# A change to a kernel

A Trainium2 kernel in raw Bass. Each change is traced through the code before it is run; then its result is given, and at the end why.

## The inputs

From the reference program:

~~~python
kernel_name = 'mk_perceiver_d1_seqx_r2_73cd9f'
~~~

The reference program's inputs, by name, type and shape:

~~~text
x: float32 [64, 32, 512]
ctx_1024: float32 [64, 257, 512]
mask_BxS2_if0: int32 [64, 257]
L0_xattn_Wk: float32 [512, 512]
L0_xattn_bk: float32 [512]
L0_xattn_Wv: float32 [512, 512]
L0_xattn_bv: float32 [512]
L0_xattn_Wq: float32 [512, 512]
L0_xattn_bq: float32 [512]
L0_xattn_Woff: float32 [80, 512]
L0_xattn_boff: float32 [80]
L0_xattn_Wo: float32 [512, 512]
L0_xattn_bo: float32 [512]
L0_attn_Wq: float32 [512, 512]
L0_attn_Wk: float32 [512, 512]
L0_attn_Wv: float32 [512, 512]
L0_attn_Wlr: float32 [512, 32]
L0_attn_Wo: float32 [512, 512]
L0_attn_conv_q: float32 [512, 4]
L0_attn_conv_k: float32 [512, 4]
L0_attn_conv_v: float32 [512, 4]
L0_attn_W_in_init: float32 [1, 4, 16, 32]
L0_attn_W_out_init: float32 [1, 4, 16, 32]
L0_ffn_gate_w: float32 [8, 512]
L0_ffn_expert_w: float32 [8, 512, 512]
~~~

## The kernel

This version passes the check below. Parts that the changes do not touch are left out, as marked.

~~~python
from contextlib import ExitStack
import numpy as np
import concourse.bass as bass
from concourse import mybir
F32 = mybir.dt.float32
I32 = mybir.dt.int32
ALU = mybir.AluOpType
ACT = mybir.ActivationFunctionType
AX = mybir.AxisListType.X
P = 128
B, L, D = 64, 32, 512
M = 257
H, HD = 16, 32
NK = 5
KC = D // P
HQ = P // HD
BG = 8
NG = B // BG
GT = BG * L
TT = GT // P
C = 16
DI = 4
E = 8
TAIL, HEAD = 8, 36
W = TAIL + HEAD
PAIRS = BG // 2
TILES = B * L // P
SLOTS = (B * L + E * (P - 1)) // P
EPS = 1e-5
NEG = -1e30
ATT_SCALE = float(HD) ** -0.5
MAGIC = 12582912.0
CI, CNEG, CBM, CHM, CCA, CMC = 0, P, 2 * P, 3 * P, 4 * P, 5 * P
CREF = CMC + M
CQ = CREF + 2 * NK
CONE = CQ + 1
CORD = CONE + 1
CTRI = CORD + E
CIOTA = CTRI + P
CROW = CIOTA + P
CN = CROW + TILES
def shape_constants():
# ... lines 43 to 52 left out
    c[:, CMC:CMC + M] = ((np.arange(M) - TAIL) % M)[None, :]
    left = -NK // 2
    c[:, CREF:CREF + 2 * NK] = np.tile(np.arange(left, NK + left), 2)[None, :]
    c[:, CQ] = p % L
# ... lines 57 to 61 left out
    c[:, CROW:CROW + TILES] = (tile // TT * P + p[:, None]) * TT + tile % TT - B * L
    return c
class Count:
    def __init__(self, sem, per=1, base=None):
        self.sem, self.per = sem, per
        self.base = (32 if per == 16 else per + 1) if base is None else base
    def at(self, i, j):
        return i * self.per + j + self.base
class Round:
    def __init__(self, i, p):
        self.i, self.p, self.r = i, p, 2 * i + p
    def next(self):
        return Round(self.i + self.p, 1 - self.p)
    def prev(self):
        return Round(self.i + self.p - 1, 1 - self.p)
def rounds(eng, n, emit, start=0):
    first, p = start // 2, start % 2
    pairs = (n - start - 1) // 2
    with eng.Fori(first, first + pairs) as i:
        emit(Round(i, p), False)
        emit(Round(i, p).next(), False)
    for r in range(start + 2 * pairs, n):
        emit(Round(r // 2, r % 2), r == n - 1)
def runs(t, ahead):
    return not isinstance(t.r, int) or t.r + ahead < NG
class Chain:
    def __init__(self, eng, count, i, settle=None):
        self.eng, self.count, self.i, self.n, self.settle = eng, count, i, 0, settle
    def link(self, instruction):
        self.n += 1
        instruction.then_inc(self.count.sem, 1)
        self.eng.wait_ge(self.count.sem, self.count.at(self.i, self.n))
        if self.settle:
            self.settle(self.eng)
    def close(self):
        assert self.n == self.count.per, (self.n, self.count.per)
def bc(ap, axis, n):
    shape = list(ap.shape)
    return ap.unsqueeze(axis).broadcast_to(shape[:axis] + [n] + shape[axis:])
# ... lines 101 to 103 left out
def layer_norm(nc, m, chain, x, h, stats, mv, rstd, var, std, tiles):
    for t in range(tiles):
        chain.link(nc.vector.bn_stats(stats[:, t, :], x[:, t, :]))
    m.settle(chain.eng)
    for t in range(tiles):
        last = nc.vector.bn_aggr(mv[:, t, :], stats[:, t, :])
    last.then_inc(var.sem, 1)
    chain.eng.wait_ge(std.sem, std.at(chain.i, 1))
    chain.link(nc.vector.reciprocal(rstd[:, 0:tiles], rstd[:, 0:tiles]))
    last = None
    for t in range(tiles):
        last = nc.vector.tensor_scalar(h[:, t, :], x[:, t, :], mv[:, t, 0:1], rstd[:, t:t + 1],
                                       ALU.subtract, ALU.mult)
    return last
LN_LINKS = TT + 1
# ... lines 119 to 138 left out
        sem, value = self.full(i, names[0])
# ... lines 140 to 145 left out
        sem, value = self.used(i, read[0])
# ... lines 147 to 152 left out
        last = max(x for x in range(len(self.names)) if x % self.banks == n)
        sem, value = self.used(i, self.names[last])
        return sem, value - self.read[self.reader[self.names[last]]].per
class Mem:
# ... lines 157 to 159 left out
    def sb(self, name, shape, dt=F32):
        return self.ctx.enter_context(self.nc.sbuf_tensor(f"{self.tag}_{name}", shape, dt))
    def ps(self, name, shape, dt=F32):
        return self.ctx.enter_context(self.nc.psum_tensor(f"{self.tag}_psum_{name}", shape, dt))
    def count(self, name, per=1, base=None):
        self.counts.append(Count(self.ctx.enter_context(self.nc.semaphore(f"{self.tag}_sem_{name}")), per, base))
        return self.counts[-1]
    def start(self, eng):
        for c in self.counts:
            if c.base:
                eng.sem_inc(c.sem, c.base)
    def settle(self, eng):
        if self.passed is None:
            self.passed = self.ctx.enter_context(self.nc.semaphore(f"{self.tag}_sem_passed"))
        eng.sem_inc(self.passed, 1)
def project_phase(nc, a, k):
    with ExitStack() as ctx:
        m = Mem(nc, ctx, "pj")
        xs = [m.sb(f"x{p}", [P, TT, D]) for p in range(2)]
        h = m.sb("h", [P, TT, D])
        hT = [m.sb(f"hT{p}", [P, KC, GT]) for p in range(2)]
        QT = [m.sb(f"QT{p}", [P, KC, GT]) for p in range(2)]
        off = m.sb("off", [P, TT, H * NK])
        stats, mv, rstd = m.sb("st", [P, TT, 6]), m.sb("mv", [P, TT, 2]), m.sb("rs", [P, TT])
        Wq, bq = m.sb("Wq", [P, KC, D]), m.sb("bq", [P, KC])
        Woff, boff = m.sb("Woff", [P, KC, H * NK]), m.sb("boff", [P, H * NK])
# ... lines 186 to 192 stand in the diff
        x_in = [m.count(f"x_in{p}", 16) for p in range(2)]
        q_out = [m.count(f"q_out{p}", 16) for p in range(2)]
        w_in, wq_in = m.count("w_in"), m.count("wq_in")
# ... lines 196 to 204 stand in the diff
        @block.sync
        def _(sp):
            def load(t):
                sp.wait_ge(h_done.sem, h_done.at(t.r - 1, 0))
                sp.dma_start(xs[t.p][:], a["x_tok"][bass.ds(t.r, 1)].rearrange("o t p d -> (o p) t d")).then_inc(x_in[t.p].sem, 16)
            load(Round(0, 0))
            sp.dma_start(k["const"][:], a["const"]).then_inc(w_in.sem, 16)
            load(Round(0, 1))
            sp.dma_start(Wq[:], a["xWq"]).then_inc(wq_in.sem, 16)
            sp.dma_start(bq[:], a["xbq"]).then_inc(wq_in.sem, 16)
            sp.dma_start(Woff[:], a["xWoff"]).then_inc(wq_in.sem, 16)
            sp.dma_start(boff[:], a["xboff"].partition_broadcast(P)).then_inc(wq_in.sem, 16)
            sp.dma_start(mask_i[:], a["mask"]).then_inc(wq_in.sem, 16)
            rounds(sp, NG, lambda t, last: load(t), 2)
            for name, w in k["weights"].items():
                src = a[name].partition_broadcast(P) if len(a[name].shape) == 1 else a[name]
                sp.dma_start(w[:], src).then_inc(w_in.sem, 16)
            sp.wait_ge(w_in.sem, w_in.at(0, 16 * (1 + len(k["weights"]))))
# ... lines 223 to 228 stand in the diff
                chain = Chain(dve, link, t.r)
# ... lines 230 to 246 stand in the diff
                pairs = bass.ds(t.r * PAIRS, PAIRS)
# ... lines 248 to 278 stand in the diff
            step = Chain(dve, plink, 0)
            step.link(nc.vector.tensor_copy(mask_f[:], mask_i[:]))
            step.link(nc.vector.tensor_scalar(mask_f[:], mask_f[:], -1.0, 1.0, ALU.mult, ALU.add))
            step.link(nc.vector.tensor_reduce(length[:], mask_f[:], AX, ALU.add))
            nc.vector.tensor_scalar_add(length[:], length[:], -1.0).then_inc(len_in.sem, 1)
            dve.wait_ge(len_ps.sem, len_ps.at(0, 1))
            step.link(nc.vector.tensor_copy(length_all[:, 0, :], ps_l[:, 0:B]))
            step.link(nc.vector.reciprocal(length_all[:, 1, :], length_all[:, 0, :]))
            for j, full in enumerate(span):
                pairs = bc(length_all[:, j, :], 2, NK).rearrange("p (u v) k -> p u v k", v=2)
# ... lines 289 to 295 stand in the diff
            nc.vector.tensor_copy(k["flag"], ps_l[0:1, 256:257]).then_inc(flag_done.sem, 1)
        @block.tensor
        def _(pe):
            def transposes(t):
                pe.wait_ge(h_done.sem, h_done.at(t.r, 1))
                pe.wait_ge(hT_done.sem, hT_done.at(t.r, 0))
                for j in range(TT):
                    for c in range(KC):
                        last = nc.tensor.transpose(ps_t[:, j, c * P:(c + 1) * P], h[:, j, c * P:(c + 1) * P], k["ident"])
                last.then_inc(tr_done.sem, 1)
            def group(t, last):
                pe.wait_ge(hT_done.sem, hT_done.at(t.r, TT))
                pe.wait_ge(qT_done.sem, qT_done.at(t.r, 0))
                for e in range(KC):
                    for c in range(KC):
                        mm = nc.tensor.matmul(ps_q[:, e, :], Wq[:, c, e * P:(e + 1) * P], hT[t.p][:, c, :],
                                              start=(c == 0), stop=(c == KC - 1))
                mm.then_inc(q_done.sem, 1)
# ... lines 314 to 320 stand in the diff
                                              start=(c == 0), stop=(c == KC - 1))
                mm.then_inc(o_done.sem, 1)
            pe.wait_ge(w_in.sem, w_in.at(0, 16))
            transposes(Round(0, 0))
            pe.wait_ge(wq_in.sem, wq_in.at(0, 5 * 16))
            pe.wait_ge(len_in.sem, len_in.at(0, 1))
            nc.tensor.matmul(ps_l[:, 0:B], length[:].broadcast_to([B, P]), k["const"][0:B, CI:CI + B],
                             start=True, stop=True).then_inc(len_ps.sem, 1)
            rounds(pe, NG, group)
            pe.wait_ge(bad_done.sem, bad_done.at(NG, 1))
            nc.tensor.matmul(ps_l[0:1, 256:257], bad[:, NG:NG + 1], k["ones"], start=True, stop=True).then_inc(bad_ps.sem, 1)
        @block.scalar
        def _(act):
            def deviation(t):
                act_deviation(nc, act, t.r, mv, rstd[:], var, std)
            def turned(t):
                act.wait_ge(tr_done.sem, tr_done.at(t.r, 1))
                act.wait_ge(q_done.sem, q_done.at(t.r - 1, 0))
                for j in range(TT):
                    nc.scalar.activation(hT[t.p][:, :, j * P:(j + 1) * P], ps_t[:, j, :].rearrange("p (c n) -> p c n", c=KC),
                                         ACT.Copy).then_inc(hT_done.sem, 1)
            def group(t, last):
                act.wait_ge(q_done.sem, q_done.at(t.r, 1))
                act.wait_ge(q_out[t.p].sem, q_out[t.p].at(t.i, 0))
                act.wait_ge(o_done.sem, o_done.at(t.r - 1, 0))
                for e in range(KC):
                    nc.scalar.activation(QT[t.p][:, e, :], ps_q[:, e, :], ACT.Identity,
                                         bias=bq[:, e:e + 1]).then_inc(qT_done.sem, 1)
                if not last:
                    turned(t.next())
                if runs(t, 2):
                    deviation(t.next().next())
                act.wait_ge(qT_done.sem, qT_done.at(t.r, KC))
                act.dma_start(a["q_scr"][bass.ds(t.r, 1)].rearrange("o p k t -> (o p) k t"), QT[t.p][:]).then_inc(q_out[t.p].sem, 16)
            deviation(Round(0, 0))
            turned(Round(0, 0))
            deviation(Round(0, 1))
            act.wait_ge(wq_in.sem, wq_in.at(0, 5 * 16))
            rounds(act, NG, group)
            for q in q_out:
                act.wait_ge(q.sem, q.at(NG // 2, 0))
class Interpolation:
    def __init__(self, m, nu, wr, ring, stride):
        self.nu, self.wr = nu, wr
        self.tent = [m.sb(f"tent{r}", [P, nu * NK, wr]) for r in range(ring)]
        self.prod = m.sb("prod", [P, nu * NK, wr])
        self.wtent = m.sb("wtent", [P, nu * NK, wr])
        self.A = m.sb("A", [P, nu, stride])
        self.s = m.sb("s", [P, nu, NK])
        self.e = m.sb("e", [P, nu, NK])
        self.top, self.tot = m.sb("top", [P, nu]), m.sb("tot", [P, nu])
    def pool_difference(self, nc, r, rows, ix):
        return nc.gpsimd.tensor_tensor(self.tent[r][:], bc(rows, 1, self.nu * NK), bc(ix, 2, self.wr), ALU.subtract)
# ... lines 374 to 377 left out
    def dve_scores(self, nc, chain, r, S):
        v = "p (u k) m -> p u k m"
        chain.link(nc.vector.tensor_tensor(self.prod[:].rearrange(v, k=NK), self.tent[r][:].rearrange(v, k=NK),
                                           bc(S, 2, NK), ALU.mult))
        chain.link(nc.vector.tensor_reduce(self.s[:].rearrange("p u k -> p (u k)"), self.prod[:], AX, ALU.add))
        chain.link(nc.vector.tensor_reduce(self.top[:], self.s[:], AX, ALU.max))
        return nc.vector.tensor_tensor(self.s[:], self.s[:], bc(self.top[:], 2, NK), ALU.subtract)
    def act_exp(self, nc):
        return nc.scalar.activation(self.e[:], self.s[:], ACT.Exp, scale=0.5 * ATT_SCALE)
    def dve_softmax(self, nc, chain):
        chain.link(nc.vector.tensor_reduce(self.tot[:], self.e[:], AX, ALU.add))
        chain.link(nc.vector.reciprocal(self.tot[:], self.tot[:]))
        return nc.vector.scalar_tensor_tensor(self.e[:], self.e[:], 0.5, bc(self.tot[:], 2, NK), ALU.mult, ALU.mult)
    def weigh(self, eng, r):
        return eng.tensor_tensor(self.wtent[:], self.tent[r][:], bc(self.e[:].rearrange("p u k -> p (u k)"), 2, self.wr),
                                 ALU.mult)
    def dve_sum(self, nc):
        return nc.vector.tensor_reduce(self.A[:, :, 0:self.wr], self.wtent[:].rearrange("p (u k) m -> p u m k", k=NK), AX, ALU.add)
    def dve_weights(self, nc, chain, r):
        chain.link(self.dve_softmax(nc, chain))
        chain.link(self.weigh(nc.vector, r))
        return self.dve_sum(nc)
    DVE_LINKS = 3 + 4
def attend_window_phase(nc, a, k):
    U = 2 * KC
    with ExitStack() as ctx:
# ... lines 404 to 408 left out
        KT, V = [m.sb(f"K{p}", [P, KC, BG, W]) for p in two], [m.sb(f"V{p}", [P, PAIRS, D]) for p in two]
# ... lines 410 to 413 left out
        ps_at, ps_av = m.ps("at", [P, KC, P]), m.ps("av", [P, 2, KC, P])
        c_in = m.count("c_in", 16)
        q_in = [m.count(f"q_in{p}", 16 * HQ) for p in two]
# ... lines 417 to 419 left out
        v_ps, v_cp = m.count("v_ps", PAIRS), m.count("v_cp", PAIRS)
        s_ps = m.count("s_ps", PAIRS)
        diff, ab, tent = m.count("diff", PAIRS), m.count("ab", PAIRS), m.count("tent", PAIRS)
        sc_done, ex_done = m.count("sc", PAIRS), m.count("ex", PAIRS)
        wt_done, wp_done = m.count("wt", PAIRS), m.count("wp", PAIRS)
        A_done, at_ps, at_cp = m.count("A", PAIRS), m.count("at_ps", PAIRS), m.count("at_cp", PAIRS)
        av_ps, av_cp = m.count("av_ps", PAIRS), m.count("av_cp", PAIRS)
        av_ps.base = 2 * PAIRS + 1
        link, xlink = m.count("link", 3), m.count("xlink", 2)
        block = ctx.enter_context(nc.Block())
        @block.sync
        def _(sp):
            def load(t, last=False):
                sp.wait_ge(cw_done.sem, cw_done.at(t.r, 0))
                sp.dma_start(craw[:], a["ctx"][bass.ds(t.r, 1), :, :, 0:W * BG].rearrange("o p c w -> (o p) c w")).then_inc(c_in.sem, 16)
# ... lines 435 to 437 left out
                for hq in range(HQ):
                    rows = slice(hq * HD, (hq + 1) * HD)
                    sp.dma_start(Qblk[t.p][rows, :, :, hq * L:(hq + 1) * L],
                                 a["q_scr"][bass.ds(t.r, 1), rows].rearrange("o p k (b q) -> (o p) k b q", q=L)
                                 ).then_inc(q_in[t.p].sem, 16)
            load(Round(0, 0))
            rounds(sp, NG, load, 1)
        @block.gpsimd
        def _(pool):
# ... lines 447 to 450 left out
            def reorder(t):
                pool.wait_ge(c_in.sem, c_in.at(t.r, 16))
                pool.wait_ge(v_ps.sem, v_ps.at(t.r - 1, 0))
                m.settle(pool)
                nc.gpsimd.tensor_copy(cw[t.p][:, :, :, 0:W], craw[:].rearrange("p c (m b) -> p c b m", b=BG)).then_inc(cw_done.sem, 1)
            def difference(t, j):
                pool.wait_ge(wp_done.sem, wp_done.at(t.r, j - 1))
                ix = k["ix"][:, bass.ds(t.r * PAIRS + j, 1)].rearrange("p u g v k -> p (u g v k)")
                ip.pool_difference(nc, j % 2, k["const"][:, CMC:CMC + W], ix).then_inc(diff.sem, 1)
            def group(t, last):
                for j in range(PAIRS):
                    pool.wait_ge(wt_done.sem, wt_done.at(t.r, j + 1))
                    pool.wait_ge(A_done.sem, A_done.at(t.r, j))
                    m.settle(pool)
                    ip.weigh(nc.gpsimd, j % 2).then_inc(wp_done.sem, 1)
                    if j + 2 < PAIRS:
                        difference(t, j + 2)
                    elif not last:
                        difference(t.next(), j + 2 - PAIRS)
                    if j == 0 and not last:
                        reorder(t.next())
            difference(Round(0, 0), 0)
            difference(Round(0, 0), 1)
            rounds(pool, NG, group)
        @block.vector
        def _(dve):
            def values(t, j):
                dve.wait_ge(v_ps.sem, v_ps.at(t.r, j + 1))
                dve.wait_ge(av_ps.sem, av_ps.at(t.r - 1, j + 1 - PAIRS))
                nc.vector.tensor_tensor(V[t.p][:, j, :], ps_kv[:, j % 2, :], bv[:], ALU.add).then_inc(v_cp.sem, 1)
            def scores(t, j):
# ... lines 482 to 484 left out
                ip.dve_scores(nc, Chain(dve, link, t.r * PAIRS + j), j % 2, S).then_inc(sc_done.sem, 1)
            def group(t, last):
                for j in range(PAIRS):
                    dve.wait_ge(ex_done.sem, ex_done.at(t.r, j + 1))
                    ip.dve_softmax(nc, Chain(dve, xlink, t.r * PAIRS + j)).then_inc(wt_done.sem, 1)
                    if j + 1 < PAIRS:
                        scores(t, j + 1)
                    elif not last:
                        scores(t.next(), 0)
                    for v in ((1, 2), (3,), (), ())[j]:
                        values(t, v)
                    if j == PAIRS - 1 and not last:
                        values(t.next(), 0)
                    dve.wait_ge(wp_done.sem, wp_done.at(t.r, j + 1))
                    dve.wait_ge(at_ps.sem, at_ps.at(t.r, j))
                    ip.dve_sum(nc).then_inc(A_done.sem, 1)
# ... lines 501 to 503 left out
            values(Round(0, 0), 0)
            scores(Round(0, 0), 0)
            rounds(dve, NG, group)
        @block.tensor
        def _(pe):
# ... lines 509 to 515 left out
            def values(t, j):
# ... lines 517 to 520 left out
                for c in range(KC):
                    rows = cw[t.p][:, c, 2 * j:2 * j + 2, :].rearrange("p b m -> p (b m)")
                    mm = nc.tensor.matmul(ps_kv[:, j % 2, :], rows, Wv[:, c, :], start=(c == 0), stop=(c == KC - 1))
                mm.then_inc(v_ps.sem, 1)
            def scores(t, j):
                if j == 0:
                    pe.wait_ge(q_in[t.p].sem, q_in[t.p].at(t.i, 16 * HQ))
# ... lines 528 to 541 left out
            def context(t, j):
# ... lines 543 to 545 left out
                for u in range(U):
                    b, g = u % 2, u // 2
                    rows = slice(b * 64, b * 64 + W)
                    mm = nc.tensor.matmul(ps_av[:, b, g, :], V[t.p][rows, j, g * P:(g + 1) * P], AT[rows, g, :],
                                          start=True, stop=True)
                mm.then_inc(av_ps.sem, 1)
            def group(t, last):
                n = t.next()
                for j in range(PAIRS):
                    turn(t, j)
                    if j + 2 < PAIRS:
                        scores(t, j + 2)
                    elif not last:
                        scores(n, j + 2 - PAIRS)
                    context(t, j)
                    if not last:
                        if j == 0:
                            pe.wait_ge(cw_done.sem, cw_done.at(n.r, 1))
                        for e in (2 * j, 2 * j + 1):
                            keys(n, e) if e < KC else values(n, e - KC)
            pe.wait_ge(zero.sem, zero.at(0, 5))
            first = Round(0, 0)
# ... lines 568 to 576 left out
            rounds(pe, NG, group)
        @block.scalar
        def _(act):
# ... lines 580 to 593 left out
            def group(t, last):
                n = t.next()
                for j in range(PAIRS):
                    if j in (1, 2) and not last:
                        keys(n, 2 * j - 2)
                        keys(n, 2 * j - 1)
                    act.wait_ge(at_ps.sem, at_ps.at(t.r, j + 1))
                    act.wait_ge(av_ps.sem, av_ps.at(t.r, j))
                    nc.scalar.activation(AT[:], ps_at[:], ACT.Copy).then_inc(at_cp.sem, 1)
                    if j + 2 < PAIRS:
                        weights(t, j + 2)
                    elif not last:
                        weights(n, j + 2 - PAIRS)
                    act.wait_ge(av_ps.sem, av_ps.at(t.r, j + 1))
                    if j == 0:
                        act.wait_ge(c_out[t.p].sem, c_out[t.p].at(t.i, 0))
                    for hq in range(HQ):
                        rows = slice(hq * HD, (hq + 1) * HD)
                        mm = nc.scalar.activation(
                            cT[t.p][rows].rearrange("p c (q b) -> p b c q", b=BG)[:, 2 * j:2 * j + 2],
                            ps_av[rows, :, :, hq * L:(hq + 1) * L], ACT.Copy)
                    mm.then_inc(av_cp.sem, 1)
                    if j + 3 < PAIRS:
                        tents(t, j + 3)
                    elif not last:
                        tents(n, j + 3 - PAIRS)
                act.wait_ge(av_cp.sem, av_cp.at(t.r, PAIRS))
                act.dma_start(a["c_scr"][bass.ds(t.r, 1)].rearrange("o p k t -> (o p) k t"), cT[t.p][:]).then_inc(c_out[t.p].sem, 16)
            for e in range(KC):
                keys(Round(0, 0), e)
            tents(Round(0, 0), 0)
            tents(Round(0, 0), 1)
            weights(Round(0, 0), 0)
            weights(Round(0, 0), 1)
            tents(Round(0, 0), 2)
            rounds(act, NG, group)
            for c in c_out:
                act.wait_ge(c.sem, c.at(NG // 2, 0))
def attend_all_phase(nc, a, k):
    MT = [(0, P), (P, P), (2 * P, M - 2 * P)]
    with ExitStack() as ctx:
        m = Mem(nc, ctx, "aa")
        craw, cb = m.sb("craw", [P, KC, M * BG]), m.sb("cb", [P, KC, M])
        Q, Qblk = m.sb("Q", [P, KC, GT]), m.sb("Qb", [P, KC, P])
        KT, V = m.sb("K", [P, KC, M]), m.sb("V", [P, len(MT), D])
        AT, cT = m.sb("AT", [P, len(MT), P]), m.sb("cT", [P, KC, GT])
        Wk, Wv, bk, bv = (k["weights"][n] for n in ("xWk", "xWv", "xbk", "xbv"))
        ip = Interpolation(m, 1, M, 1, M)
# ... lines 642 to 648 left out
        link, plink = m.count("link", KC * ip.DVE_LINKS), m.count("plink", HQ)
        block = ctx.enter_context(nc.Block())
        @block.sync
        def _(sp):
            with sp.Fori(0, NG) as i:
                sp.wait_ge(av_cp.sem, av_cp.at(i * BG, 0))
                sp.dma_start(craw[:], a["ctx"][bass.ds(i, 1)].rearrange("o p c w -> (o p) c w")).then_inc(c_in.sem, 16)
                sp.dma_start(Q[:], a["q_scr"][bass.ds(i, 1)].rearrange("o p k t -> (o p) k t")).then_inc(q_in.sem, 16)
                sp.wait_ge(av_cp.sem, av_cp.at(i * BG + BG, 0))
                sp.dma_start(a["c_scr"][bass.ds(i, 1)].rearrange("o p k t -> (o p) k t"), cT[:]).then_inc(c_out.sem, 16)
            sp.wait_ge(c_out.sem, c_out.at(NG, 0))
        @block.gpsimd
        def _(pool):
# ... lines 662 to 664 left out
            with pool.Fori(0, NG) as i:
                pool.wait_ge(q_in.sem, q_in.at(i, 16))
                m.settle(pool)
                with pool.Fori(0, PAIRS) as u:
                    for v in range(2):
                        r = i * BG + u * 2 + v
                        pool.wait_ge(s_ps.sem, s_ps.at(r, 0))
                        m.settle(pool)
                        steps = Chain(pool, plink, r, m.settle)
                        for hq in range(HQ):
                            rows = slice(hq * HD, hq * HD + HD)
                            steps.link(nc.gpsimd.tensor_copy(Qblk[rows, :, hq * L:(hq + 1) * L],
                                                             Q[rows, :, bass.ds(u * 2 * L + v * L, L)]))
                        pool.sem_inc(qb_done.sem, 1)
                        for g in range(KC):
                            pool.wait_ge(A_done.sem, A_done.at(r, g))
                            ix = k["ix"][:, bass.ds(i * PAIRS + u, 1), g, v, :].rearrange("p b k -> p (b k)")
                            ip.pool_difference(nc, 0, k["const"][:, CMC:CMC + M], ix).then_inc(diff.sem, 1)
                            pool.wait_ge(diff.sem, diff.at(r, g + 1))
        @block.vector
        def _(dve):
            with dve.Fori(0, B) as r:
                chain = Chain(dve, link, r)
                dve.wait_ge(v_ps.sem, v_ps.at(r, 1))
                for t, (_, n) in enumerate(MT):
                    last = nc.vector.tensor_tensor(V[0:n, t, :], ps[0:n, t, :], bv[0:n, :], ALU.add)
                last.then_inc(v_cp.sem, 1)
                for g in range(KC):
# ... lines 693 to 695 left out
                    ip.dve_scores(nc, chain, 0, ps[:, g:g + 1, 0:M]).then_inc(sc_done.sem, 1)
                    dve.wait_ge(ex_done.sem, ex_done.at(r, g + 1))
                    dve.wait_ge(at_ps.sem, at_ps.at(r, g))
                    ip.dve_weights(nc, chain, 0).then_inc(A_done.sem, 1)
                chain.close()
        @block.tensor
        def _(pe):
            with pe.Fori(0, B) as r:
                pe.wait_ge(cb_done.sem, cb_done.at(r, 1))
                pe.wait_ge(sc_done.sem, sc_done.at(r, 0))
                for e in range(KC):
                    for c in range(KC):
                        last = nc.tensor.matmul(ps[:, e, 0:M], Wk[:, c, e * P:(e + 1) * P], cb[:, c, :],
# ... lines 709 to 718 left out
                for g in range(KC):
                    last = nc.tensor.matmul(ps[:, g, 0:M], Qblk[:, g, :], KT[:, g, :], start=True, stop=True)
# ... lines 721 to 734 left out
        def _(act):
            with act.Fori(0, NG) as i:
                act.wait_ge(c_in.sem, c_in.at(i, 16))
                act.wait_ge(c_out.sem, c_out.at(i, 0))
                with act.Fori(0, BG) as b:
                    r = i * BG + b
                    act.wait_ge(v_ps.sem, v_ps.at(r, 0))
                    raw = craw[:].rearrange("p c (m b) -> p c m b", b=BG)[:, :, :, bass.ds(b, 1)]
# ... lines 743 to 745 left out
                    for e in range(KC):
                        last = nc.scalar.activation(KT[:, e, :], ps[:, e, 0:M], ACT.Identity, bias=bk[:, e:e + 1])
                    last.then_inc(k_cp.sem, 1)
                    for g in range(KC):
# ... lines 750 to 760 left out
                        for hq in range(HQ):
                            rows = slice(hq * HD, (hq + 1) * HD)
                            last = nc.scalar.activation(cT[rows, g, :].rearrange("p (q b) -> p q b", b=BG)[:, :, bass.ds(b, 1)],
                                                        ps_av[rows, hq * L:(hq + 1) * L].unsqueeze(2),
                                                        ACT.Copy)
                        last.then_inc(av_cp.sem, 1)
FRONT = ([("y0", "dve"), ("y1", "dve"), ("t0", "act"), ("t1", "act")]
         + [(f"q{e}", "dve") for e in range(KC)] + [("lr", "dve")] + [(f"{n}{e}", "dve") for n in "kv" for e in range(KC)])
LINKS = 2 * (2 + 4) + 2 * 4
BEGIN = [("sk0", "dve"), ("sq0", "dve"), ("vt0", "act"), ("kt0", "act"), ("si0", "dve")]
END = [("khT1", "act"), ("qhT1", "act")] + [(f"qk1{h}", "dve") for h in range(HQ)] + [("o1", "act")]
TURN = [("khT0", "act"), ("qhT0", "act")]
LEAVE = [("z0", "dve"), ("z1", "dve")]
BACK = (BEGIN + END + TURN + LEAVE + [("up", "dve")] + [(f"qk0{h}", "dve") for h in range(HQ)]
# ... lines 775 to 778 left out
def fast_phase(nc, a, k):
    S2 = 2 * KC
    FIRST, LAST, AFTER = (Round(r // 2, r % 2) for r in (0, NG - 1, NG))
    with ExitStack() as ctx:
        m = Mem(nc, ctx, "fw")
        front, back = Ring(m, "front", 4, FRONT), Ring(m, "back", 4, BACK)
        cT, xs = m.sb("cT", [P, KC, GT]), m.sb("x", [P, TT, D])
        x1 = [m.sb(f"x1{p}", [P, TT, D]) for p in range(2)]
        h, x2 = m.sb("h", [P, TT, D]), m.sb("x2", [P, TT, D])
        stats, mv, rstd = m.sb("st", [P, TT, 6]), m.sb("mv", [P, TT, 2]), m.sb("rs", [P, TT])
# ... lines 789 to 793 left out
        chunks = range(L // C)
# ... lines 795 to 797 left out
        qk = m.sb("qk", [P, HQ, KC, P])
# ... lines 799 to 802 left out
        at, atT = m.sb("at", [P, 2, KC, P]), m.sb("atT", [P, 2, KC, P])
# ... lines 804 to 808 left out
        const = k["const"]
        neg, own = const[:, CNEG:CNEG + P], const[:, CBM:CBM + BG]
        head, causal = const[:, CHM:CHM + P], const[:, CCA:CCA + P]
# ... lines 812 to 817 left out
        flink, clink, rlink = m.count("flink", LN_LINKS + 1), m.count("clink", 3 * KC * 2), m.count("rlink")
# ... lines 819 to 822 left out
        link, slink = m.count("link", LINKS), m.count("slink", 3)
        block = ctx.enter_context(nc.Block())
        @block.sync
        def _(sp):
            def load(t):
                sp.wait_ge(x1_done.sem, x1_done.at(t.r, 0))
                sp.dma_start(cT[:], a["c_scr"][bass.ds(t.r, 1)].rearrange("o p k t -> (o p) k t")).then_inc(c_in.sem, 16)
                sp.dma_start(xs[:], a["x_lb"][bass.ds(t.r, 1)].rearrange("o p t d -> (o p) t d")).then_inc(x_in.sem, 16)
            def store(t):
                sp.wait_ge(x2_done.sem, x2_done.at(t.r, 1))
                sp.dma_start(a["x2_scr"][bass.ds(t.r, 1)].rearrange("o p t d -> (o p) t d"), x2[:]).then_inc(x_out.sem, 16)
            def group(t, last):
                if not last:
                    load(t.next())
                store(t.prev())
            load(FIRST)
            load(FIRST.next())
            rounds(sp, NG, group, 1)
# ... lines 841 to 843 left out
        def _(pool):
            m.start(pool)
            def first_tokens(i):
                pool.wait_ge(hT_done.sem, hT_done.at(i, 1))
                pool.wait_ge(*front.full(i, "y0"))
                m.settle(pool)
                for c in range(KC):
                    src = bc(bc(hT[:, c, 0:BG], 1, HQ), 3, DI)
                    last = nc.gpsimd.tensor_copy(hx[:, c, :].rearrange("p (h b d) -> p h b d", h=HQ, b=BG), src)
                last.then_inc(hx_done.sem, 1)
            def keep(t):
                pool.wait_ge(x1_done.sem, x1_done.at(t.r, 1))
                pool.wait_ge(x_out.sem, x_out.at(t.r, 0))
                m.settle(pool)
                nc.gpsimd.tensor_copy(x2[:], x1[t.p][:]).then_inc(kept.sem, 1)
            def group(t, last):
                keep(t.prev())
                if not last:
                    first_tokens(t.next().r)
            first_tokens(0)
            first_tokens(1)
            rounds(pool, NG, group, 1)
            keep(LAST)
        @block.vector
        def _(dve):
            st = Chain(dve, slink, 0)
# ... lines 870 to 872 left out
            for hq in range(HQ):
                rows, cols = slice(hq * HD, (hq + 1) * HD), slice(hq * HD, (hq + 1) * HD)
                for dst, src in ((win0, wi), (wout0, wt)):
                    nc.vector.tensor_copy(dst[rows, :, cols].rearrange("p g (b d) -> p g b d", b=BG), bc(src[rows], 2, BG))
                last = nc.vector.tensor_copy(wrow0[rows, :, cols], wr[rows])
# ... lines 878 to 880 left out
            def enter(t):
                ch, x, i = Chain(dve, flink, t.r), x1[t.p], t.r
                dve.wait_ge(x_in.sem, x_in.at(i, 16))
                dve.wait_ge(kept.sem, kept.at(i - 2, 1))
                for j in range(TT):
                    dve.wait_ge(*front.full(i, f"y{j}"))
                    nc.vector.tensor_tensor(x[:, j, :], front.bank(f"y{j}"), xs[:, j, :], ALU.add).then_inc(front.read["dve"].sem, 1)
                dve.wait_ge(*front.used(i, "y1"))
                ch.link(nc.vector.tensor_tensor(x[:], x[:], bc(bo[:], 1, TT), ALU.add))
                dve.sem_inc(x1_done.sem, 1)
                layer_norm(nc, m, ch, x, h, stats, mv, rstd, var, std, TT).then_inc(h_done.sem, 1)
                ch.close()
            def convolve(t, fills):
                for fill in fills:
                    n, b = "qkv".index(fill[0]), int(fill[1])
                    y, at_ = f[t.p][fill[0]][:, b, :], n * KC + b
                    ch = Chain(dve, clink, t.r)
# ... lines 898 to 909 left out
            def rates_in(t):
                dve.wait_ge(*front.full(t.r, "lr"))
                nc.vector.tensor_scalar(lr[:], front.bank("lr")[:, 0:6 * H].rearrange("p (c n) -> p c n", c=3), 0.001, None,
                                        ALU.add).then_inc(z_done.sem, 1)
# ... lines 914 to 918 left out
            def rates_out(t):
# ... lines 920 to 922 left out
                for hq in range(HQ):
                    rows = slice(hq * HD, (hq + 1) * HD)
                    src = out[rows, 2, :].rearrange("p (g h j) -> p g h j", g=KC, h=HQ)[:, :, hq, :]
                    copy = nc.vector.tensor_copy(lrf[t.p][rows], src)
                copy.then_inc(lr_done.sem, 1)
# ... lines 928 to 936 left out
            def weights(t, ch, c):
                dve.wait_ge(e_done.sem, e_done.at(t.r, c + 1))
                rows = e[c][:].rearrange("p j (n d) -> p (j n) d", d=DI)
# ... lines 940 to 947 left out
                nc.vector.tensor_tensor(rows, rows, bc(flat, 2, DI), ALU.mult).then_inc(p_done.sem, 1)
            def causal_products(i, c):
                for h_ in range(HQ):
                    n = f"qk{c}{h_}"
                    dve.wait_ge(*back.full(i, n))
                    nc.vector.tensor_tensor(qk[:, h_], back.bank(n, KC), bc(causal, 1, KC),
                                            ALU.mult).then_inc(back.read["dve"].sem, 1)
                dve.wait_ge(*back.used(i, f"qk{c}{HQ - 1}"))
                dve.sem_inc(qk_done.sem, 1)
            def add_own_heads(i, ch, fill, j, old, new):
                dve.wait_ge(*back.full(i, fill))
                g4 = grad[:, j, :].rearrange("p (g n) -> p g n", g=KC)
                nc.vector.tensor_tensor(g4, back.bank(fill, KC), bc(head, 1, KC), ALU.mult).then_inc(back.read["dve"].sem, 1)
                dve.wait_ge(*back.used(i, fill))
                return nc.vector.tensor_tensor(new[:], old[:], g4, ALU.add)
            def masked(i, fill, j):
                dve.wait_ge(*back.full(i, fill))
                nc.vector.tensor_tensor(at[:, j], back.bank(fill, KC), bc(neg, 1, KC), ALU.add).then_inc(back.read["dve"].sem, 1)
            def maxima(i, ch, it):
                dve.wait_ge(*back.used(i, f"so{it}"))
                ch.link(nc.vector.tensor_reduce(atop[:], at[:].rearrange("p j g n -> p (j g) n"), AX, ALU.max))
                nc.vector.tensor_scalar(atop[:], atop[:], -ATT_SCALE, None, ALU.mult).then_inc(s_done.sem, 1)
            def normalise(t, ch, it):
# ... lines 971 to 977 left out
                nc.vector.tensor_tensor(by, by, bc(asum[:], 2, P), ALU.mult).then_inc(n_done.sem, 1)
# ... lines 979 to 981 left out
            def leave(t, i):
                dve.wait_ge(kept.sem, kept.at(t.r, 1))
                for j in range(TT):
                    dve.wait_ge(*back.full(i, f"z{j}"))
                    nc.vector.tensor_tensor(x2[:, j, :], back.bank(f"z{j}"), x2[:, j, :], ALU.add).then_inc(back.read["dve"].sem, 1)
                dve.wait_ge(*back.used(i, "z1"))
                dve.sem_inc(x2_done.sem, 1)
            def group(t, last, has_prev=True):
                n, i = t.next(), t.r
                ch = Chain(dve, link, i)
                ahead = (lambda *fills: None) if last else (lambda *fills: convolve(n, fills))
                exponents(i, ch, 0)
                masked(i, "si0", 0)
                dve.wait_ge(lr_done.sem, lr_done.at(i, 1))
                weights(t, ch, 0)
                if has_prev:
                    causal_products(i, 1)
                else:
                    back.skip_reads(dve, "dve", i, *END, *LEAVE)
                if not last:
                    enter(n)
                if has_prev:
                    leave(t.prev(), i)
                add_own_heads(i, ch, "up", 0, wout0, wout).then_inc(w_done.sem, 1)
                causal_products(i, 0)
                masked(i, "so0", 1)
                maxima(i, ch, 0)
                normalise(t, ch, 0)
                ahead("q0", "q1", "q2", "q3")
                step_weights(i, ch, 0)
                masked(i, "si1", 0)
                masked(i, "so1", 1)
                maxima(i, ch, 1)
                if not last:
                    rates_in(n)
                ahead("k0", "k1")
                normalise(t, ch, 1)
                if not last:
                    rates_add(n)
                ahead("k2", "k3", "v0", "v1")
                step_weights(i, ch, 1)
                ahead("v2", "v3")
                exponents(i, ch, 1)
                if not last:
                    rates_out(n)
                weights(t, ch, 1)
                ch.close()
# ... lines 1029 to 1040 left out
        def _(pe):
# ... lines 1042 to 1113 left out
            def group(t, last, has_prev=True):
# ... lines 1115 to 1176 left out
        def _(act):
            act.wait_ge(setup.sem, setup.at(0, 1))
            def take(i, fill, dst, parts=KC):
                act.wait_ge(*back.full(i, fill))
                nc.scalar.activation(dst, back.bank(fill, parts), ACT.Copy).then_inc(back.read["act"].sem, 1)
            def deviation(t):
                act_deviation(nc, act, t.r, mv, rstd[:], var, std)
            def turned(t):
# ... lines 1185 to 1187 left out
                act.wait_ge(*front.used(t.r, "t1"))
# ... lines 1189 to 1216 left out
            def group(t, last, has_prev=True):
                n, i = t.next(), t.r
                ahead = (lambda *fills: None) if last else (lambda *fills: base(n, *fills))
                take(i, "vt0", vt[0][:])
                take(i, "kt0", kt[:])
                exponentials(i, 0)
                if has_prev:
                    end(i)
                else:
                    back.skip_reads(act, "act", i, *END, *LEAVE)
                take(i, "khT0", khT[0][:])
                take(i, "qhT0", qhT[0][:])
                if not last:
                    deviation(n)
                    turned(n)
                row_exponentials(i, 0)
                ahead("q0", "q1", "q2", "q3")
                take(i, "ti0", atT[:, 0])
                take(i, "to0", atT[:, 1])
                take(i, "o0", oT[:, :, 0:P])
                ahead("k0", "k1")
                row_exponentials(i, 1)
                if not last:
                    rates_exp(n)
                ahead("k2", "k3", "v0", "v1")
                take(i, "ti1", atT[:, 0])
                take(i, "to1", atT[:, 1])
                if not last:
                    rates_ln(n)
                ahead("v2", "v3")
                take(i, "vt1", vt[1][:])
                exponentials(i, 1)
                take(i, "wo", wrow[:])
# ... lines 1250 to 1259 left out
def running_sum(nc, chain, bufs, n):
    src, dst = bufs
    step = 1
    while step < n:
        nc.vector.tensor_copy(dst[:, 0:step], src[:, 0:step])
        chain.link(nc.vector.tensor_tensor(dst[:, step:n], src[:, step:n], src[:, 0:n - step], ALU.add))
        src, dst, step = dst, src, 2 * step
# ... lines 1267 to 1271 left out
def experts_phase(nc, a, k):
    with ExitStack() as ctx:
        m = Mem(nc, ctx, "ex")
        const = k["const"]
        order, before = const[:, CORD:CORD + E], const[:, CTRI:CTRI + P]
        number, rows = const[:, CIOTA:CIOTA + P], const[:, CROW:CROW + TILES]
# ... lines 1278 to 1298 left out
        row_done, expert_done, plink = m.count("row"), m.count("expert"), m.count("plink")
# ... lines 1300 to 1312 left out
        def _(sp):
            def load(t):
                sp.wait_ge(h_done.sem, h_done.at(t.r - 1, 0))
                sp.dma_start(xs[t.p][:], a["x2_scr"][bass.ds(t.r, 1)].rearrange("o p t d -> (o p) t d")).then_inc(x_in[t.p].sem, 16)
# ... lines 1317 to 1322 left out
        def _(pool):
# ... lines 1324 to 1327 left out
            def index(t, buf, n):
                nc.gpsimd.tensor_copy(buf[:], row[:, bass.ds(t.r, 1)]).then_inc(index_done[n].sem, 1)
# ... lines 1330 to 1355 left out
        def _(dve):
            def norm(t):
                dve.wait_ge(x_in[t.p].sem, x_in[t.p].at(t.i, 16))
                dve.wait_ge(*turn.full(t.r - 2, "t1"))
                layer_norm(nc, m, Chain(dve, nlink, t.r), xs[t.p], h[t.p], stats, mv, rstd, var, std, TT).then_inc(h_done.sem, 1)
# ... lines 1361 to 1368 left out
            nc.vector.tensor_tensor(chosen[:], chosen[:], bc(best[:], 2, E), ALU.is_equal).then_inc(slot_in.sem, 1)
# ... lines 1370 to 1391 left out
            nc.vector.tensor_tensor(in_tile[:], in_tile[:], bc(rows, 2, SLOTS), ALU.mult).then_inc(slot_in.sem, 1)
            step.link(nc.vector.tensor_tensor(passed[:], bc(number[0:1, 0:SLOTS], 2, E), bc(end[0:1, :], 1, SLOTS), ALU.is_ge))
            step.link(nc.vector.tensor_reduce(expert_f[:], passed[:], AX, ALU.add))
            nc.vector.tensor_scalar(expert[:], expert_f[:], float(E - 1), None, ALU.min).then_inc(expert_done.sem, 1)
            dve.wait_ge(slot_ps.sem, slot_ps.at(0, 3))
            nc.vector.tensor_scalar(row[:], ps_s[:, 2 * P:2 * P + SLOTS], float(B * L), None, ALU.add).then_inc(row_done.sem, 1)
            def slot_norm(t):
                dve.wait_ge(g_in[t.p].sem, g_in[t.p].at(t.i, 16))
                dve.wait_ge(*gturn[t.p].full(t.i - 1, "t"))
                layer_norm(nc, m, Chain(dve, glink, t.r), xg[t.p], hg[t.p], stats, mv, rstd, gvar, gstd, 1).then_inc(gh_done.sem, 1)
            def slot_sum(t):
                dve.wait_ge(gh_done.sem, gh_done.at(t.r, 1))
                nc.vector.tensor_tensor(xh[t.p][:], xg[t.p][:, 0, :], hg[t.p][:, 0, :], ALU.add).then_inc(gx_done.sem, 1)
            def result(t):
# ... lines 1406 to 1409 left out
                nc.vector.tensor_tensor(res[t.p][:], prod[t.p].bank("y"), xh[t.p][:], ALU.add).then_inc(prod[t.p].read["dve"].sem, 1)
# ... lines 1411 to 1426 left out
        def _(pe):
# ... lines 1428 to 1434 left out
            def group(t, last):
                pe.wait_ge(*turn.used(t.r, "t1"))
                pe.wait_ge(*gate.free(t.r, "g"))
                for c in range(KC):
                    mm = nc.tensor.matmul(gate.bank("g")[0:E, 0:GT], Wg[:, c, :], hT[:, c].rearrange("p t n -> p (t n)"),
                                          start=(c == 0), stop=(c == KC - 1))
                mm.then_inc(gate.filled.sem, 1)
                if not last:
                    turned(t.next())
# ... lines 1444 to 1479 left out
        def _(act):
# ... lines 1481 to 1486 left out
            def group(t, last):
                if not last:
                    deviation(t.next())
                act.wait_ge(*gate.full(t.r, "g"))
                nc.scalar.activation(scores[:, bass.ds(t.r * TT, TT), :], gate.bank("g")[0:E, 0:GT].rearrange("p (t n) -> p t n", t=TT),
                                     ACT.Copy).then_inc(gate.read["act"].sem, 1)
                if not last:
                    turned(t.next())
# ... lines 1495 to 1507 left out
        k = {"const": m.sb("const", [P, CN]), "ix": m.sb("ix", [P, B // 2, KC, 2, NK])[:]}
# ... lines 1509 to 1562 left out
~~~

## The check

Each version is built for the chip and then run in the instruction-level simulator with its race detector on. The run must end, and the outputs must be finite and agree with the reference within bounds. A version can fail by a data race, a semaphore race, a deadlock, NaN or inf, wrong values, a read of memory that it has not written, or a refusal by the build. The simulator fills memory that was never written with NaN and refuses most reads of bytes that still belong to an earlier tile.

## Change 1, to the kernel above

~~~diff
--- before.py
+++ after.py
@@ -186,7 +186,7 @@
         mask_i, mask_f = m.sb("mi", [B, M], I32), m.sb("mf", [B, M])
         length, length_all = m.sb("len", [B, 1]), m.sb("lena", [P, 2, B])
         span = [m.sb(f"span{j}", [P, B // 2, KC, 2 * NK]) for j in range(2)]
-        t0, t1 = (m.sb(f"t{j}", [P, PAIRS * KC * 2 * NK]) for j in range(2))
+        t0 = m.sb("t0", [P, PAIRS * KC * 2 * NK])
         bad = m.sb("bad", [P, NG + 1])
         ps_t, ps_q, ps_o = m.ps("t", [P, TT, D]), m.ps("q", [P, KC, GT]), m.ps("o", [P, TT, H * NK])
         ps_l = m.ps("l", [P, 512])
@@ -196,9 +196,9 @@
         h_done = m.count("h_done")
         tr_done, hT_done = m.count("tr"), m.count("hT", TT)
         q_done, qT_done = m.count("q"), m.count("qT", KC)
-        o_done, off_done = m.count("o"), m.count("off")
-        link, olink = m.count("link", LN_LINKS), m.count("olink")
-        plink, slink = m.count("plink"), m.count("slink", 17)
+        o_done, off_added, off_done = m.count("o"), m.count("offa"), m.count("off")
+        link = m.count("link", LN_LINKS)
+        plink, slink = m.count("plink"), m.count("slink", 13)
         len_ps, len_in, bad_done, bad_ps = m.count("lps"), m.count("lin"), m.count("bd"), m.count("bp")
         flag_done, var, std = m.count("flag"), m.count("var"), m.count("std")
         block = ctx.enter_context(nc.Block())
@@ -223,6 +223,17 @@
         @block.gpsimd
         def _(pool):
             m.start(pool)
+            def by_head(t, last):
+                pool.wait_ge(off_added.sem, off_added.at(t.r, 1))
+                m.settle(pool)
+                for b in range(P // L):
+                    for hq in range(HQ):
+                        src = off[b * L:(b + 1) * L].rearrange("p t (g h k) -> p t g h k", g=KC, h=HQ)[:, :, :, hq, :]
+                        dst = k["ix"][hq * L:(hq + 1) * L, bass.ds(t.r * PAIRS, PAIRS)].rearrange(
+                            "p (t u) g v k -> p t u g v k", t=TT)[:, :, b // 2, :, b % 2]
+                        copy = nc.gpsimd.tensor_copy(dst, src)
+                copy.then_inc(off_done.sem, 1)
+            rounds(pool, NG, by_head)
         @block.vector
         def _(dve):
             def norm(t):
@@ -230,17 +241,10 @@
                 dve.wait_ge(x_in[t.p].sem, x_in[t.p].at(t.i, 16))
                 dve.wait_ge(tr_done.sem, tr_done.at(t.r, 0))
                 layer_norm(nc, m, chain, xs[t.p], h, stats, mv, rstd, var, std, TT).then_inc(h_done.sem, 1)
-            def offsets(t, chain):
+            def offsets(t):
                 dve.wait_ge(o_done.sem, o_done.at(t.r, 1))
                 dve.wait_ge(off_done.sem, off_done.at(t.r, 0))
-                chain.link(nc.vector.tensor_tensor(off[:], ps_o[:], bc(boff[:], 1, TT), ALU.add))
-                for b in range(P // L):
-                    for hq in range(HQ):
-                        src = off[b * L:(b + 1) * L].rearrange("p t (g h k) -> p t g h k", g=KC, h=HQ)[:, :, :, hq, :]
-                        dst = k["ix"][hq * L:(hq + 1) * L, bass.ds(t.r * PAIRS, PAIRS)].rearrange(
-                            "p (t u) g v k -> p t u g v k", t=TT)[:, :, b // 2, :, b % 2]
-                        last = nc.vector.tensor_copy(dst, src)
-                last.then_inc(off_done.sem, 1)
+                nc.vector.tensor_tensor(off[:], ps_o[:], bc(boff[:], 1, TT), ALU.add).then_inc(off_added.sem, 1)
             def positions(t):
                 step = Chain(dve, slink, t.r)
                 dve.wait_ge(off_done.sem, off_done.at(t.r, 1))
@@ -248,31 +252,28 @@
                 rows = k["ix"][:, pairs].rearrange("p u g v k -> p (u g) (v k)")
                 ix = k["ix"][:, pairs].rearrange("p u g v k -> p (u g v k)")
                 n_, rn = (full[:, pairs].rearrange("p u g v -> p (u g v)") for full in span)
-                step.link(nc.vector.tensor_tensor(rows, rows, bc(k["const"][:, CREF:CREF + 2 * NK], 1, PAIRS * KC), ALU.add))
-                step.link(nc.vector.tensor_scalar(ix, ix, k["const"][:, CQ:CQ + 1], None, ALU.add))
+                step.link(nc.vector.scalar_tensor_tensor(rows, bc(k["const"][:, CREF:CREF + 2 * NK], 1, PAIRS * KC),
+                                                         k["const"][:, CQ:CQ + 1], rows, ALU.add, ALU.add))
                 step.link(nc.vector.tensor_tensor(t0[:], ix, rn, ALU.mult))
                 step.link(nc.vector.tensor_scalar(t0[:], t0[:], MAGIC, None, ALU.add))
-                step.link(nc.vector.tensor_scalar(t0[:], t0[:], -MAGIC, None, ALU.add))
-                step.link(nc.vector.tensor_tensor(t0[:], t0[:], n_, ALU.mult))
+                step.link(nc.vector.scalar_tensor_tensor(t0[:], t0[:], -MAGIC, n_, ALU.add, ALU.mult))
                 step.link(nc.vector.tensor_tensor(ix, ix, t0[:], ALU.subtract))
                 step.link(nc.vector.tensor_tensor(t0[:], ix, n_, ALU.mult))
-                step.link(nc.vector.tensor_scalar(t0[:], t0[:], 0.0, None, ALU.is_lt))
-                step.link(nc.vector.tensor_tensor(t0[:], t0[:], n_, ALU.mult))
+                step.link(nc.vector.scalar_tensor_tensor(t0[:], t0[:], 0.0, n_, ALU.is_lt, ALU.mult))
                 step.link(nc.vector.tensor_tensor(ix, ix, t0[:], ALU.add))
-                step.link(nc.vector.tensor_scalar(ix, ix, 1.0 / (M - 1), 2.0, ALU.mult, ALU.mult))
-                step.link(nc.vector.tensor_scalar(ix, ix, -1.0, 1.0, ALU.add, ALU.add))
-                step.link(nc.vector.tensor_scalar(ix, ix, float(M), -1.0, ALU.mult, ALU.add))
-                step.link(nc.vector.tensor_scalar(ix, ix, 0.5, None, ALU.mult))
-                nc.vector.tensor_scalar(t0[:], ix, float(HEAD - 1), None, ALU.is_ge)
-                step.link(nc.vector.tensor_scalar(t1[:], ix, float(M - TAIL), None, ALU.is_lt))
-                step.link(nc.vector.tensor_tensor(t0[:], t0[:], t1[:], ALU.mult))
+                step.link(nc.vector.tensor_scalar(ix, ix, 2.0 / (M - 1), -1.0, ALU.mult, ALU.add))
+                step.link(nc.vector.tensor_scalar(ix, ix, 1.0, float(M), ALU.add, ALU.mult))
+                step.link(nc.vector.tensor_scalar(ix, ix, -1.0, 0.5, ALU.add, ALU.mult))
+                step.link(nc.vector.tensor_scalar(t0[:], ix, float(M - TAIL), None, ALU.is_lt))
+                step.link(nc.vector.scalar_tensor_tensor(t0[:], ix, float(HEAD - 1), t0[:], ALU.is_ge, ALU.mult))
                 step.close()
                 nc.vector.tensor_reduce(bad[:, bass.ds(t.r, 1)], t0[:], AX, ALU.max).then_inc(bad_done.sem, 1)
-            def group(t, last):
+            def group(t, last, has_prev=True):
                 if runs(t, 2):
                     norm(t.next().next())
-                offsets(t, Chain(dve, olink, t.r))
-                positions(t)
+                offsets(t)
+                if has_prev:
+                    positions(t.prev())
             norm(Round(0, 0))
             norm(Round(0, 1))
             dve.wait_ge(wq_in.sem, wq_in.at(0, 5 * 16))
@@ -289,7 +290,10 @@
                 for g in range(KC):
                     last = nc.vector.tensor_copy(full[:, :, g, :].rearrange("p u (v k) -> p u v k", v=2), pairs)
             step.link(last)
-            rounds(dve, NG, group)
+            group(Round(0, 0), False, False)
+            rounds(dve, NG - 1, group, 1)
+            group(Round((NG - 1) // 2, (NG - 1) % 2), True)
+            positions(Round((NG - 1) // 2, (NG - 1) % 2))
             dve.wait_ge(bad_done.sem, bad_done.at(NG, 0))
             nc.vector.tensor_reduce(bad[:, NG:NG + 1], bad[:, 0:NG], AX, ALU.max).then_inc(bad_done.sem, 1)
             dve.wait_ge(bad_ps.sem, bad_ps.at(0, 1))
@@ -314,7 +318,7 @@
                 if not last:
                     transposes(t.next())
                 pe.wait_ge(qT_done.sem, qT_done.at(t.r, KC))
-                pe.wait_ge(off_done.sem, off_done.at(t.r, 0))
+                pe.wait_ge(off_added.sem, off_added.at(t.r, 0))
                 for j in range(TT):
                     for c in range(KC):
                         mm = nc.tensor.matmul(ps_o[:, j, :], QT[t.p][:, c, j * P:(j + 1) * P], Woff[:, c, :],
~~~

### Trace

1. Hunks in order:
- Buffers: `t1` goes; `t0` stays as [P, 160] fp32.
- Counts: `olink` goes, `off_added` arrives (per 1, base 2), and `slink` goes from 17 to 13.
- Pool: a new `by_head` runs the 16 copies from `off` to `k["ix"]`, waits on `off_added` and increments `off_done`.
- Vector: `offsets` keeps only the bias add from `ps_o` to `off`, and increments `off_added`.
- Vector: `positions` is rewritten with `scalar_tensor_tensor` and fewer steps.
- Vector: `group` runs `positions` one round late, with a peeled head and tail.
- Tensor: the wait before the `ps_o` matmuls moves from `off_done` to `off_added`.

2. Link count. The calls to `step.link` in `positions` are: rows add (1), `ix*rn` (2), MAGIC (3), -MAGIC times n (4), subtract (5), times n (6), is_lt times n (7), add (8), three scalar steps on `ix` (9, 10, 11), is_lt (12), is_ge times `t0` (13). That is 13, so `step.close()` holds against `m.count("slink", 13)`. The base becomes 14. Round 0 waits for 15 to 27 and round 1 starts at 28. Every increment is waited for before the next.

3. Round coverage on Vector. `group(Round(0, 0), False, False)` handles r=0. `rounds(dve, 7, group, 1)` has first=0, p=1, pairs=(7-1-1)//2=2. The loop i=0,1 emits r=1,2,3,4; the tail `range(5, 7)` emits 5 and 6; then r=7 is called explicitly. `offsets` therefore sees 0..7.
`positions(t.prev())` sees 0..6, and the last line gives 7. `Round(i,1).prev()` is `Round(i+1-1, 0)`, r=2i. `Round(i+1,0).prev()` is `Round(i,1)`, r=2i+1. Both are right.
`norm` is called for 0 and 1 up front, 2 from r=0, 3..6 from the loop, and 7 from r=5 (5+2<8). r=6 and r=7 add none. Each round is normalised once.

4. Round coverage on Pool. `rounds(pool, NG, by_head)` has pairs=(8-0-1)//2=3, so the loop covers 0..5 and the tail covers 6 and 7. There are eight increments of `off_done` and eight of `off_added`.

5. Can Pool read `off` before it is written, or Vector overwrite it early? `pool.wait_ge(off_added.sem, off_added.at(t.r, 1))` wants t+3, reached from base 2 after t+1 adds complete. Round 0 wants 3 and round 7 wants 10. The increment rides on the adding instruction, so it marks completion. Vector's `off_done.at(t.r, 0)` wants t+2, so the copies of t-1 are complete before `off` is rewritten. At t=0 it wants 2, the base given by `m.start(pool)`, which runs before `by_head`. Both directions are ordered.

6. Does the increment on only the last of 16 Pool copies cover the other fifteen? The copies write `k["ix"]` at partitions `hq * L:(hq + 1) * L`; the last writes only 96..127. `attend_all_phase` chains its own per-quadrant Pool copies one by one, which raises the suspicion. The Trainium skill (GPSIMD Engine Reference) says that every core receives every instruction, that an instruction completes when all eight cores are done, that idle cores still answer, and that writes count once landed. It warns that consecutive Pool instructions are no barrier for a read of what another core wrote. None of the 16 copies reads `ix` or another copy's output; all read `off`, which Vector wrote. Each core works in order (the skill's TensorE page calls GPSIMD strict FIFO per Q7), so completion of copy 16 on all cores follows that core's share of copies 1..15. By the skill the increment covers them; how finely the detector models this is a residual risk.

7. Is the copy legal on Pool? Both operands are SBUF fp32 and span 32 partitions starting at 0, 32, 64 or 96. The source is [32, t 2, g 4, k 5]. The destination, after `[:, :, b // 2, :, b % 2]`, is also [32, 2, 4, 5]. No PSUM operand moves to Pool; the add from `ps_o` stays on Vector. Input and output start in different quadrants when b != hq. The Trainium skill states no ban on this for a Pool copy, nor a confirmation, so a little doubt stays.

8. Do `by_head(t+1)` and `positions(t)` collide in `ix`? The first writes pairs 4(t+1)..4(t+1)+3, the second touches 4t..4t+3. For t=0 these are pairs 4..7 and 0..3, disjoint. `positions(t)` waits `off_done.at(t.r, 1)` = t+3, the copies of round t, before its first read of `ix`. The peeled `positions(7)` waits for 10, which is the eighth increment.

9. `ps_o`. Tensor waits `off_added.at(t.r, 0)` = t+2, meaning the add of round t-1 has finished reading `ps_o`. No other reader of `ps_o` is added: Pool reads only `off`. The earlier release is sound.

10. Deadlock. Tensor round t needs `off_added` of t-1, which Vector gives in `offsets(t-1)`, before `positions(t-2)`. That add needs `o_done` of t-1 and the Pool copies of t-2, which need only the add of t-2. Vector's `norm(t+2)` waits for the transposes of t+1, which Tensor issues in group t before its `off_added` wait. There is no cycle.

11. `t0` as the only scratch. The old unlinked is_ge write is gone. Now `t0 = (ix < 249)` is linked, then `(ix >= 35) * t0` reads it and is linked, then the reduce reads it. The next `positions` writes `t0` at link 2, behind that reduce on the same strict FIFO queue and after a completed link 1. In-place operands align element for element.

12. Values. The MAGIC add is still stored before -MAGIC, so the rounding trick survives. 1/256 times 2 and 2/256 are the same exact power of two. The regrouping keeps the sequence x-1, +1, times 257, -1, times 0.5. The first step is now (ref + q) + offset, with ref + q an exact integer; only a last-bit difference results. `scalar_tensor_tensor` gets in0 [P,16,10], a [P,1] scalar and in1 [P,16,10], all starting at partition 0 in SBUF; the flat forms are [P,160] throughout.

13. `passed` is now incremented by Pool and by Vector (`layer_norm`), but no printed line waits on it, and `fast_phase` uses both engines likewise. `bad_done` still gets eight increments before `at(NG, 0)` = 10, and column NG follows.

14. Weighing: no fault follows from the printed lines. The riskiest new access is Vector's read of `ix` after the sixteen Pool copies, closed by `copy.then_inc(off_done.sem, 1)` on the last copy with in-order cores, and `dve.wait_ge(off_done.sem, off_done.at(t.r, 1))`. The residual risk is a race report there. The forecast is a pass.

Verdict before the run: it passes the check (chance of passing: 80 in 100).

### Result

The version passed the check. It also gave the right result on a Trainium2 chip.

## Why change 1 passed

A near version deadlocked:

~~~text
DeadlockException: Deadlock detected!
simulate(): machine quiescent with 40 timeline(s) still parked — deadlock:
  The program has branches, so an instruction said to be still to come may never run.
  Core 0: DVE is stuck at I-8784 (FusedRegOps, just before kernel.py:106): pj_sem_x_in0 (Sem100) is 96 and must be >= 112. Everything found on this core that adds t
~~~

From that version to this one:

~~~diff
--- before.py
+++ after.py
@@ -292,5 +292,6 @@
             step.link(last)
             group(Round(0, 0), False, False)
-            rounds(dve, NG, group, 1)
+            rounds(dve, NG - 1, group, 1)
+            group(Round((NG - 1) // 2, (NG - 1) % 2), True)
             positions(Round((NG - 1) // 2, (NG - 1) % 2))
             dve.wait_ge(bad_done.sem, bad_done.at(NG, 0))
~~~

The easiest place to break is the one-round delay of `positions`, because it changes how Vector's rounds are peeled. By the code, `runs` returns true whenever `t.r` is not an `int`. Inside `Fori`, `group` therefore always emits `norm(t.next().next())`, so a round without a prefetch must stay outside the loop.

In the passing version `rounds(dve, NG - 1, group, 1)` has (7-1-1)//2 = 2 pairs. The loop runs rounds 1 to 4 and prefetches 3 to 6. Rounds 5 and 6 are integers: 5 prefetches 7 and 6 prefetches nothing. The explicit `group` does round 7.

The near version's `rounds(dve, NG, group, 1)` has (8-1-1)//2 = 3 pairs. The loop then runs rounds 1 to 6, and round 6 calls `norm` for round 8, which is never loaded. Its wait is `x_in[0].at(4, 16)` = 4·16+16+32 = 112. The four even loads raise the semaphore from 32 only to 96. The message prints exactly this: `pj_sem_x_in0` is 96 and must be >= 112.

The Pool handoff also holds. `copy.then_inc(off_done.sem, 1)` sits on the last copy, no copy reads another's output, and `positions` waits on `off_done` of its round.

The trace in hindsight. Step 3 decided it: its counts recompute, with the loop on rounds 1 to 4, the tail on 5 and 6, and the last prefetch, `norm` of round 7, from r=5. It did not say that `runs` is always true inside the loop, which is why the bound must be `NG - 1`. Step 14 ranked the Pool copies as the riskiest access instead.

The pass settles step 6's doubt about the race detector and step 7's about building a copy whose input and output start in different quadrants. The chip run gave the right result, which supports both there. Step 13 on `passed` rests on printed lines only.

To carry over. When a loop over rounds is peeled or shifted, recount which rounds fall inside `Fori`: a guard such as `runs`, which is true for every register index, cannot stop a prefetch there, so compare the last prefetch's wait value with what the loads supply.
